# A change to a kernel

A Trainium2 kernel in raw Bass. Each change is traced through the code before it is run; then its result is given, and at the end why.

## The inputs

From the reference program:

~~~python
kernel_name = 'mk_sandwich_d1_jaxref_r8_bdc7f3'
_drawn_inputs = setup_inputs
def setup_inputs(seed: int=0):
    np.random.seed(seed)
    _w = jnp.asarray
    def _L0_attn_setup():
        import jax, jax.numpy as jnp
        import numpy as np
        B, T, C = (64, 32, 128)
        N_HEAD, HEAD_SIZE, KV_RANK = (16, 64, 128)
        BLOCK_SIZE = 32
        key = jax.random.key(seed)
        ks = jax.random.split(key, 5)
        HD = N_HEAD * HEAD_SIZE
        def init(k, shape):
            fan_in = shape[0]
            bound = 1.0 / np.sqrt(fan_in)
            return jax.random.uniform(k, shape, jnp.float32, -bound, bound)
        return {'x': jax.random.normal(ks[0], (B, T, C), jnp.float32), 'w_kv_down': init(ks[1], (C, KV_RANK)), 'w_kv_up': init(ks[2], (KV_RANK, 2 * HD)), 'w_q': init(ks[3], (C, HD)), 'w_out': init(ks[4], (HD, C))}
    _L0_attn_in = _L0_attn_setup()
    def _L0_ffn_setup():
        import jax, jax.numpy as jnp
        import numpy as np
        B, S, D, F, E = (1, 128, 128, 512, 8)
        EPS = 1e-05
        def _sublayer(xs, g, b, W1e, b1e, W2e, b2e):
            mu = jnp.mean(xs, axis=-1, keepdims=True)
            var = jnp.mean(jnp.square(xs - mu), axis=-1, keepdims=True)
            h = (xs - mu) * jax.lax.rsqrt(var + EPS) * g + b
            return xs + jax.nn.relu(h @ W1e.T + b1e) @ W2e.T + b2e
        key = jax.random.key(seed)
        ks = jax.random.split(key, 4)
        x = jax.random.normal(ks[0], (B, S, D), jnp.float32)
        centroids = jax.random.normal(ks[1], (E, D), jnp.float32) * 0.1
        gamma = jnp.ones((E, D), jnp.float32)
        beta = jnp.zeros((E, D), jnp.float32)
        W1 = jax.random.normal(ks[2], (E, F, D), jnp.float32) * 0.02
        b1 = jnp.zeros((E, F), jnp.float32)
        W2 = jax.random.normal(ks[3], (E, D, F), jnp.float32) * 0.02
        b2 = jnp.zeros((E, D), jnp.float32)
        return {'x': x, 'centroids': centroids, 'gamma': gamma, 'beta': beta, 'W1': W1, 'b1': b1, 'W2': W2, 'b2': b2}
    _L0_ffn_in = _L0_ffn_setup()
    _d = {'L0_attn_x': _L0_attn_in['x'], 'L0_attn_w_kv_down': _L0_attn_in['w_kv_down'], 'L0_attn_w_kv_up': _L0_attn_in['w_kv_up'], 'L0_attn_w_q': _L0_attn_in['w_q'], 'L0_attn_w_out': _L0_attn_in['w_out'], 'L0_ffn_centroids': _L0_ffn_in['centroids'], 'L0_ffn_gamma': _L0_ffn_in['gamma'], 'L0_ffn_beta': _L0_ffn_in['beta'], 'L0_ffn_W1': _L0_ffn_in['W1'], 'L0_ffn_b1': _L0_ffn_in['b1'], 'L0_ffn_W2': _L0_ffn_in['W2'], 'L0_ffn_b2': _L0_ffn_in['b2']}
    _x0 = _d['L0_attn_x']
    _d['L0_attn_x'] = jax.random.normal(jax.random.fold_in(jax.random.key(seed), 1), (32, 256, 128), dtype=_x0.dtype)
    del _x0
    return _d
def setup_inputs(seed=0):
    import zlib
    import numpy as np
    out = dict(_drawn_inputs(seed))
    spreads = {'L0_ffn_gamma': (1.0, 0.6),
     'L0_ffn_beta': (0.0, 2.0),
     'L0_ffn_b1': (0.0, 0.755),
     'L0_ffn_b2': (0.0, 0.1)}
    factors = {}
    for name, (base, spread) in spreads.items():
        noise = np.random.default_rng([zlib.crc32(name.encode()), seed]).standard_normal(out[name].shape)
        drawn = base * np.exp(spread * noise) if base else spread * noise
        out[name] = jnp.asarray(drawn.astype(out[name].dtype))
    for name, factor in factors.items():
        out[name] = (out[name] * factor).astype(out[name].dtype)
    return out
~~~

## The kernel

This version passes the check below. Parts that the changes do not touch are left out, as marked.

~~~python
from contextlib import ExitStack
import concourse.bass as bass
from concourse import mybir
ALU = mybir.AluOpType
ACT = mybir.ActivationFunctionType
AX = mybir.AxisListType
F32 = mybir.dt.float32
F32R = mybir.dt.float32r
BF16 = mybir.dt.bfloat16
U32 = mybir.dt.uint32
I32 = mybir.dt.int32
# ... lines 12 to 23 stand in the diff
    ntok, C = x.shape
    T = 256
    NB = ntok // T
    HD = wup.shape[1] // 2
    D = 64
    NH = HD // D
    E = cent_t.shape[1]
    FB = ffn_w.shape[2] // (2 * P)
    PAIRS = NH // 2
    SLOTS = 2 * PAIRS
    ITERS = NB // 2
# ... lines 35 to 41 stand in the diff
        def sb(name, shape, dt=F32):
            return ctx.enter_context(nc.sbuf_tensor(name, shape, dt))
# ... lines 44 to 47 left out
        psT = ps("psT", [P, 2, T])
# ... lines 49 to 59 left out
        gam = sb("gam", [P, E])
        bet = sb("bet", [P, E])
        wx = sb("wx", [P, E, 2 * FB * P + FB + 1])
        B1, W2 = FB * P, FB * P + FB
        ident = sb("ident", [P, P])
        mask = sb("mask", [P, 384])
        before = sb("before", [P, P], BF16)
        onesb = sb("onesb", [P, P], BF16)
        neg_half = sb("neg_half", [P, 2])
        eps_t = sb("eps_t", [P, 2])
# ... lines 70 to 72 left out
        xres = sb("xres", [P, 2, 2, P])
# ... lines 74 to 82 left out
        t_hi = sb("t_hi", [P, 2, 2, T], F32R)
        t_lo = sb("t_lo", [P, 2, 2, T], F32R)
        nmax = sb("nmax", [P, 4, 2, 2])
        rsum = sb("rsum", [P, 4, 2, 2])
# ... lines 87 to 94 stand in the diff
        st2 = sb("st2", [P, 2, 6])
        mv2 = sb("mv2", [P, 2, 2])
# ... lines 97 to 107 stand in the diff
        first = sb("first", [P, 2])
# ... lines 109 to 118 left out
        kv_t = sb("kv_t", [P, 2, HD // P, P])
        names = """w_loaded qo_loaded ffnw_loaded consts_ready kv_done kv_copied ab_done ab_hi_done ab_split
            bias_done bias_added weights_ready
            x_loaded xr_loaded st1_done mv1_done ve1_done rs1_done xn_ready xk_hi_done xn_tr xt_hi_done x_split xk_split
# ... lines 123 to 133 stand in the diff
        cnti = sb("cnti", [P, 2, E], I32)
# ... lines 135 to 138 left out
        tixi = sb("tixi", [P, TILES], I32)
        past = sb("past", [P, TILES, E])
        pastn = sb("pastn", [P, TILES, E])
        texp = sb("texp", [P, TILES])
# ... lines 143 to 170 stand in the diff
        psH = psS[:].rearrange("p b (j t) -> p (b j) t", j=2)
        psN, psY, psO = psU, psT, psZ
# ... lines 173 to 178 stand in the diff
                m0 = eng.snap(it * FU)
# ... lines 180 to 187 stand in the diff
                row = eng.value_load(ends[0:1, e:e + 1], min_val=0, max_val=(e + 1) * REGION - PAD)
                eng.dma_start(rows[bass.ds(row, PAD), :].rearrange("(t p) c -> p t c", p=P),
                              padr[:]).then_inc(S["pad_stored"], 16)
        def ffn_sp(sp):
            sp.wait_ge(S["table_ready"], 1)
            def slot(m0, n0, s, live):
                if not live(0):
                    return
                if live(FU):
# ... lines 197 to 202 stand in the diff
                             ).then_inc(f_loaded[s], 16)
            ffn_phases(sp, slot)
        def ffn_pe(pe):
            mm = nc.tensor.matmul
# ... lines 207 to 280 stand in the diff
            k = [0]
            def link(ins):
                k[0] += 1
                ins.then_inc(S["table_steps"], 1)
                dve.wait_ge(S["table_steps"], k[0])
            dve.wait_ge(S["dest_ready"], NB)
# ... lines 287 to 300 left out
            link(v.tensor_reduce(tpre[:], pastn[:], AX.X, ALU.add))
            link(v.tensor_tensor(trow[:, 0, :], tix[:], tpre[:], ALU.subtract))
            link(v.tensor_scalar(trow[:, 1, :], trow[:, 0, :], float(T), None, ALU.mult))
            link(v.scalar_tensor_tensor(trow[:, 2, :], texp[:], float(REGION), trow[:, 1, :], ALU.mult, ALU.add))
# ... lines 305 to 392 stand in the diff
            if not isinstance(value, int):
                eng.compute_val(value)
            eng.wait_ge(S["x_loaded"], 16)
            eng.wait_ge(what, value)
# ... lines 397 to 399 left out
        def phases(eng, slot):
            for s in range(SLOTS):
                slot(0, 0, s, lambda lag: s >= lag, lambda d: s // PAIRS >= d)
            if ITERS > 2:
                with hinted_loop(eng, 1, ITERS - 1) as it:
                    g0 = eng.snap(it * SLOTS)
# ... lines 406 to 414 left out
        def _(sp):
# ... lines 416 to 421 left out
            for dst_, src in ((wq_s[:], wq_t), (wo_s[:], wo)):
                sp.dma_start(dst_, src).then_inc(S["qo_loaded"], 16)
            for dst_, src in ((cent[:], cent_t), (gam[:], gamma_t), (bet[:], beta_t),
                              (wx[:, 0:E // 2], ffn_w[:, 0:E // 2]), (wx[:, E // 2:], ffn_w[:, E // 2:])):
                sp.dma_start(dst_, src).then_inc(S["ffnw_loaded"], 16)
            sp.wait_ge(S["x_loaded"], 16)
            load_x(xin, 1, 1, S["x_loaded"])
            def slot(g0, b0, s, live, live_b):
                r, db = s % PAIRS, s // PAIRS
                if r == 0 and live_b(-2):
                    sp.wait_ge(S["xn_ready"], b0 + db + 1)
                    sp.wait_ge(S["x_loaded"], 16 * (b0 + db + 2))
                    load_x(xin, db, b0 + db + 2, S["x_loaded"])
                if r == 3 and live_b(1):
# ... lines 436 to 441 stand in the diff
            FFN["sp"](sp)
        @block.tensor
        def _(pe):
            mm = nc.tensor.matmul
# ... lines 446 to 485 left out
            def slot(g0, b0, s, live, live_b):
# ... lines 487 to 588 left out
        def _(act):
            cp = lambda o, i: nc.scalar.activation(o, i, ACT.Copy)
# ... lines 591 to 600 left out
            def xt_top(par):
                cp(xt_hi[:, par, :], psM[:, 0:T]).then_inc(S["xt_hi_done"], 1)
            act.wait_ge(S["xn_tr"], 1)
            xt_top(0)
            def slot(g0, b0, s, live, live_b):
                r, db = s % PAIRS, s // PAIRS
                def exps(q, lag):
                    pb = (s - lag) % 4
                    a, z = QCOLS[q]
                    act.wait_ge(S["nmax_ready"], 2 * (g0 + s - lag) + 1 + q)
                    for h in range(2):
                        last = nc.scalar.activation(prob[:, pb, h, a:z], nscore[:, (s - lag) % 2, h, a:z], ACT.Exp,
# ... lines 613 to 618 stand in the diff
                        act.wait_ge(S["s_ready"], 2 * PAIRS * (b0 + db))
                    xt_top((db + 1) % 2)
                if r == 4 and live_b(2):
                    act.wait_ge(S["f_tr"], b0 + db - 1)
                    cp(ft[:], psM[:, 0:T]).then_inc(S["ft_ready"], 1)
                if r == 6 and live_b(1):
                    act.wait_ge(S["u_done"], PAIRS * (b0 + db))
# ... lines 626 to 639 stand in the diff
                        act.wait_ge(S["s_ready"], 2 * (g0 + s - 1))
                    cp(t_hi[:, s % 2], psT[:]).then_inc(S["t_hi_done"], 1)
                if live(4):
                    act.wait_ge(S["pt_ready"], g0 + s - 3)
                    if live(6):
                        act.wait_ge(S["z_ready"], g0 + s - 5)
                    cp(p_hi[:, s % 2], psP[:, :, 0:384]).then_inc(S["p_hi_done"], 1)
# ... lines 647 to 661 left out
        def _(dve):
            v = nc.vector
            def stats(src, st, st_done):
                for t in range(2):
                    last = v.bn_stats(st[:, t, :], src(t))
                last.then_inc(st_done, 1)
# ... lines 668 to 672 left out
            def normalise(dst_, src, mv, rs, done):
                for t in range(2):
                    last = v.tensor_scalar(dst_(t), src(t), mv[:, t, 0:1], rs(t), ALU.subtract, ALU.mult)
                last.then_inc(done, 1)
# ... lines 677 to 696 left out
            def slot(g0, b0, s, live, live_b):
                misc_early(g0, b0, s, live, live_b)
                route(b0, s, live_b, 0)
                if live(0):
                    dve.wait_ge(S["t_hi_done"], g0 + s + 1)
                    v.tensor_tensor(t_lo[:, s % 2], psT[:], t_hi[:, s % 2].bitcast(F32),
                                    ALU.subtract).then_inc(S["t_split"], 1)
                route(b0, s, live_b, 1)
                if setup_slot(s, live):
                    matrices_rest(2 * s + 2)
                    matrices_rest(2 * s + 3)
                def score_max(q):
                    p1, n1 = (s - 1) % 4, (s - 1) % 2
                    a, z = QCOLS[q]
                    wait_apart(dve, S["s_ready"], 2 * (g0 + s - 1) + 1 + q)
                    for h in range(2):
                        last = v.tensor_tensor_reduce(nscore[:, n1, h, a:z], psQ[q][:, h, :], mask[:, a:z],
                                                      -1.0, -MASKED, ALU.add, ALU.min, nmax[:, p1, h, q:q + 1])
                    last.then_inc(S["nmax_ready"], 1)
                if live(1):
                    score_max(0)
                route(b0, s, live_b, 2)
                if live(4):
                    dve.wait_ge(S["p_hi_done"], g0 + s - 3)
                    v.tensor_tensor(p_lo[:, s % 2], psP[:, :, 0:384], p_hi[:, s % 2].bitcast(F32),
                                    ALU.subtract).then_inc(S["p_split"], 1)
                route(b0, s, live_b, 3)
                if live(1):
                    score_max(1)
                route(b0, s, live_b, 4)
                if live(2):
                    p2 = (s - 2) % 4
                    dve.wait_ge(S["probs_ready"], 2 * (g0 + s - 1))
                    v.reciprocal(rinv[:, p2].rearrange("p h q -> p (h q)"),
                                 rsum[:, p2].rearrange("p h q -> p (h q)")).then_inc(S["rinv_ready"], 1)
                misc_late(g0, b0, s, live, live_b)
                if live(5):
                    dve.wait_ge(S["z_hi_done"], g0 + s - 4)
                    v.tensor_tensor(z_lo[:, (s - 5) % 2], psZ[:], z_hi[:, (s - 5) % 2].bitcast(F32),
                                    ALU.subtract).then_inc(S["z_split"], 1)
            def route(b0, s, live_b, k):
                r, db = s % PAIRS, s // PAIRS
                if r not in (5, 6) or not live_b(2):
                    return
# ... lines 741 to 751 stand in the diff
                            last = v.scalar_tensor_tensor(hitr[:, t, :], scv[:, t, :], best[:, t:t + 1], rev_e[:],
                                                          ALU.is_ge, ALU.mult)
                        last.then_inc(S["argmax_steps"], 1)
                    elif k == 2:
                        dve.wait_ge(S["argmax_steps"], 3 * n + 2)
                        v.tensor_reduce(first[:], hitr[:], AX.X, ALU.max).then_inc(S["argmax_steps"], 1)
                    elif k == 3:
                        dve.wait_ge(S["argmax_steps"], 3 * n + 3)
# ... lines 760 to 762 left out
                else:
                    if k == 4 and db == 0 and not live_b(0):
                        dve.wait_ge(S["dest_steps"], 3 * n + 3)
                        v.tensor_copy(ends[:], base[:, 1 - db, :]).then_inc(S["ends_ready"], 1)
                    if k == 0:
                        dve.wait_ge(S["ranked"], n + 1)
                        v.tensor_tensor(dsv, scv, base[:, db, :].unsqueeze(1).broadcast_to([P, 2, E]), ALU.add)
                        v.tensor_tensor(base[:, 1 - db, :], psM[:, 2 * E:3 * E], base[:, db, :],
                                        ALU.add).then_inc(S["dest_steps"], 1)
                    elif k == 1:
                        dve.wait_ge(S["dest_steps"], 3 * n + 1)
                        v.tensor_tensor(dsel[:], dsv, oh[:], ALU.mult).then_inc(S["dest_steps"], 1)
                    elif k == 2:
                        dve.wait_ge(S["dest_steps"], 3 * n + 2)
                        v.tensor_reduce(dstf[:], dsel[:], AX.X, ALU.add).then_inc(S["dest_steps"], 1)
                    elif k == 3:
                        dve.wait_ge(S["dest_steps"], 3 * n + 3)
# ... lines 780 to 789 stand in the diff
                if r == 2 and live_b(-1):
                    prep_turned((db + 1) % 2, b0 + db + 2)
                if r == 3 and live_b(-2):
# ... lines 793 to 802 stand in the diff
                    dve.wait_ge(S["a_tr"], b0 + db)
                    stats(lambda t: psM[:, t * P:(t + 1) * P], st2, S["st2_done"])
            def misc_late(g0, b0, s, live, live_b):
                r, db = s % PAIRS, s // PAIRS
# ... lines 807 to 813 left out
                    aggregate(st1, mv1, S["st1_done"], S["mv1_done"], 2)
# ... lines 815 to 821 stand in the diff
                    aggregate(st2, mv2, S["st2_done"], S["mv2_done"], b0 + db)
            dve.wait_ge(S["consts_ready"], 1)
            phases(dve, slot)
            FFN["dve"](dve)
        @block.gpsimd
        def _(pool):
            g = nc.gpsimd
            def inv_sqrt(dst_, ve, src, mv_done, ve_done, done, n):
                pool.wait_ge(mv_done, n)
                g.tensor_tensor(ve[:], src, eps_t[:], ALU.add).then_inc(ve_done, 1)
                pool.wait_ge(ve_done, n)
                g.tensor_tensor(dst_, ve[:], neg_half[:], ALU.pow).then_inc(done, 1)
# ... lines 834 to 841 left out
            def step(ins):
                nst[0] += 1
                ins.then_inc(steps, 1)
                pool.wait_ge(steps, nst[0])
# ... lines 846 to 858 left out
            step(g.iota(iota_i[:], [[REGION, E]], base=0, channel_multiplier=0))
            step(g.tensor_copy(base[:, 0, :], iota_i[:]))
            step(g.tensor_copy(regb[:], iota_i[:]))
# ... lines 862 to 867 stand in the diff
            pool.wait_ge(S["pads_ready"], 1)
            pool.dma_start(rows[E * REGION:E * REGION + T, :].rearrange("(t p) c -> p t c", p=P),
                           padr[:, 0:2]).then_inc(S["rows_written"], 16)
            prep_split(0, 1)
            def normalise(dst_, src, mv, rs, done):
                for t in range(2):
                    last = g.tensor_scalar(dst_(t), src(t), mv[:, t, 0:1], rs(t), ALU.subtract, ALU.mult)
                last.then_inc(done, 1)
# ... lines 876 to 882 left out
            def slot(g0, b0, s, live, live_b):
                r, db = s % PAIRS, s // PAIRS
# ... lines 885 to 924 stand in the diff
                    if live_b(1):
                        wait_apart(pool, S["z_ready"], PAIRS * (b0 + db))
                    prep_split((db + 1) % 2, b0 + db + 2)
                if r == 6 and live_b(-2):
                    prep_norm(db, b0 + db + 3)
# ... lines 930 to 939 stand in the diff
           L0_ffn_gamma, L0_ffn_beta, L0_ffn_W1, L0_ffn_b1, L0_ffn_W2, L0_ffn_b2):
# ... lines 941 to 944 left out
    C = shape[-1]
    HD = L0_attn_w_q.shape[1]
    E, F, _ = L0_ffn_W1.shape
# ... lines 948 to 971 left out
~~~

## The check

Each version is built for the chip and then run in the instruction-level simulator with its race detector on. The run must end, and the outputs must be finite and agree with the reference within bounds. A version can fail by a data race, a semaphore race, a deadlock, NaN or inf, wrong values, a read of memory that it has not written, or a refusal by the build. The simulator fills memory that was never written with NaN and refuses most reads of bytes that still belong to an earlier tile.

## Change 1, to the kernel above

~~~diff
--- before.py
+++ after.py
@@ -12,12 +12,10 @@
 P = 128
 EPS = 1e-5
 MASKED = -3.0e38
-C_RSTD = 128
-C_SHIFT = 129
-C_RSTD2 = 130
-C_SCORE = 131
-C_ID = 132
-ROW = 136
+C_GAIN = 128
+C_EPS = 129
+C_ID = 130
+ROW = 132
 NOWHERE = 1 << 20
 QCOLS = ((0, P), (P, 3 * P))
 def block_kernel(nc, x, wd_t, wup, wq_t, wo, cent_t, gamma_t, beta_t, ffn_w, out):
@@ -35,7 +33,6 @@
     PAD = 2 * T
     REGION = ntok + T
     TILES = ntok // T + E - 1
-    TILES += -TILES % 8
     assert C == P and PAIRS == 8 and NB % 2 == 0 and ITERS >= 2
     rows = nc.dram_tensor("routed_rows", [E * REGION + T, ROW], F32, kind="Internal").ap()
     with ExitStack() as ctx:
@@ -87,8 +84,8 @@
         rinv = sb("rinv", [P, 4, 2, 2])
         nscore = sb("nscore", [P, 2, 2, 384])
         prob = sb("prob", [P, 4, 2, 384])
-        p_hi = sb("p_hi", [P, 2, 2, 384], F32R)
-        p_lo = sb("p_lo", [P, 2, 2, 384], F32R)
+        p_both = sb("p_both", [P, 2, 2, 2, 384], F32R)
+        p_hi, p_lo = p_both[:, 0], p_both[:, 1]
         z_hi = sb("z_hi", [P, 2, 2, T], F32R)
         z_lo = sb("z_lo", [P, 2, 2, T], F32R)
         at = sb("at", [P, T])
@@ -97,11 +94,19 @@
         ve2 = sb("ve2", [P, 2])
         rs2 = sb("rs2", [P, 2])
         an = sb("an", [P, 2, P])
+        x1 = sb("x1", [P, 2, 2, P])
         pay = sb("pay", [P, 2, 2, ROW])
         st3 = sb("st3", [P, 2, 6])
         mv3 = sb("mv3", [P, 2, 2])
         ve3 = sb("ve3", [P, 2])
+        rs3 = sb("rs3", [P, 2])
         w3 = sb("w3", [P, 3, 2])
+        rstd2 = sb("rstd2", [P, 2])
+        sq2 = sb("sq2", [P, 2])
+        best = sb("best", [P, 2])
+        ea = sb("ea", [P, 2])
+        ea1 = sb("ea1", [P, 2])
+        alpha = sb("alpha", [P, 2])
         fn = sb("fn", [P, 2, P])
         ft = sb("ft", [P, T])
         hitr = sb("hitr", [P, 2, E])
@@ -123,11 +128,9 @@
             t_ready t_hi_done t_split s_ready nmax_ready probs_ready rinv_ready norm_ready pt_ready p_hi_done p_split
             z_ready z_hi_done z_split u_done u_copied a_tr st2_done mv2_done ve2_done rs2_done a_norm x1_ready
             st3_done mv3_done r3_steps f_ready f_tr ft_ready scored argmax_steps onehot_ready ranked dest_steps
-            dest_ready rows_written"""
+            dest_ready rows_written x1_stored nn_stored exp_done alpha_steps gain_steps gain_ready"""
         S = {n: sem(n) for n in names.split()}
         FU = 8
-        W1W = FB * P + FB
-        WW = W1W + FB * P + 1
         regb = sb("regb", [P, E])
         padr = sb("padr", [P, PAD // P, ROW])
         cnt = sb("cnt", [P, E])
@@ -143,28 +146,30 @@
         tpre = sb("tpre", [P, TILES])
         trow = sb("trow", [P, 3, TILES])
         table = sb("table", [P, TILES, 2], I32)
-        fin = sb("fin", [P, FU, 2, ROW])
-        ff = sb("ff", [P, FU, 2, P])
-        nn = sb("nn", [P, 2, P])
-        nt = sb("nt", [P, 2, T])
-        wst = sb("wst", [P, 4, WW])
-        assert 2 * HD == 2 * FB * T
+        late = prob[:].rearrange("p a h k -> p (a h k)")
+        FIN = FU * 2 * ROW
+        fin = late[:, 0:FIN].rearrange("p (f t c) -> p f t c", f=FU, t=2)
+        gg = late[:, FIN:FIN + 4 * P].rearrange("p (b t c) -> p b t c", b=2, t=2)
+        nt_hi = sb("nt_hi", [P, 2, T], F32R)
+        nt_lo = sb("nt_lo", [P, 2, T], F32R)
+        w1 = sb("w1", [P, E, 2, FB * P], F32R)
+        w1st = p_both[:].rearrange("p m b h k -> p (m b h k)")[:, 0:4 * FB * P].rearrange(
+            "p (b m f) -> p b m f", b=2, m=2)
+        w2st = kv_t[:].rearrange("p (b m) j c -> p b (m j c)", b=2).rearrange("p b (m f) -> p (b m) f", m=2)
+        biases = sb("biases", [P, E, FB + 1])
+        bst = sb("bst", [P, 4, FB + 1])
+        assert 2 * HD == 2 * FB * T and HD // P == 2 * FB
         hid = wup_s[:].rearrange("p (b j t) -> p b j t", b=2, j=FB)
         yt = sb("yt", [P, T])
-        ea = sb("ea", [P, FU, 2])
-        ea1 = sb("ea1", [P, 2])
-        alpha = sb("alpha", [P, FU, 2])
-        gg = sb("gg", [P, 2, 2, P])
         gst = sb("gst", [P, 2, 6])
         carry = sb("carry", [P, 1])
         gmv = sb("gmv", [P, 2, 2, 2])
-        gve = sb("gve", [P, 2])
+        gve = sb("gve", [P, 2, 2])
         grs = sb("grs", [P, 2, 2])
-        on = sb("on", [P, 2, P])
-        res = sb("res", [P, 2, 2, P])
-        for n in """pads_ready pad_stored ends_ready table_steps table_ready wst_ready exp_done nt_ready
-            relu_a relu_d ff_done nn_ready n_tr h_done yt_done yt_ready y_tr alpha_steps g_steps gmv_ready gve_done
-            grs_ready on_ready res_ready""".split():
+        on = sb("on", [P, 2, 2, P])
+        for n in """pads_ready pad_stored ends_ready table_steps table_ready w1_hi_done w1_split w1st_ready w2st_ready
+            nt_hi_done nt_ready relu_a relu_d n_tr h_done yt_done yt_ready y_tr g_steps gmv_ready gve_done
+            grs_ready on_ready""".split():
             S[n] = sem(n)
         f_loaded = [sem(f"f_loaded{i}") for i in range(FU)]
         stored = [sem(f"stored{i}") for i in range(FU)]
@@ -173,6 +178,7 @@
         def hinted_loop(eng, first, end):
             return nc.Fori(first, end, engines=bass.OrderedEngineSet([eng.engine]), hint_back_edge=True)
         def ffn_phases(eng, slot):
+            rest = TILES % FU
             for s in range(FU):
                 slot(0, 0, s, lambda lag: s >= lag)
             with hinted_loop(eng, 1, TILES // FU) as it:
@@ -180,8 +186,11 @@
                 n0 = eng.snap(it * 16)
                 for s in range(FU):
                     slot(m0, n0, s, lambda lag: True)
-            for s in range(5):
-                slot(TILES, TILES // FU * 16, s, lambda lag: s < lag)
+            n = TILES // FU
+            for s in range(FU):
+                slot(n * FU, n * 16, s, lambda lag: s - lag < rest)
+            for s in range(rest + 6 - FU):
+                slot((n + 1) * FU, (n + 1) * 16, s, lambda lag: s + FU - lag < rest)
         def pad(eng, experts):
             eng.wait_ge(S["ends_ready"], 1)
             for e in experts:
@@ -197,6 +206,7 @@
                     sp.wait_ge(stored[s], n0 + n0)
                 row = sp.value_load(table[0:1, bass.ds(m0 + s, 1), 0], min_val=0, max_val=E * REGION)
                 if s == 0 and not live(FU):
+                    sp.wait_ge(S["z_ready"], PAIRS * NB)
                     sp.wait_ge(S["rows_written"], 16 + 32 * NB)
                     sp.wait_ge(S["pad_stored"], 16 * E)
                 sp.dma_start(fin[:, s], rows[bass.ds(row, T), :].rearrange("(t p) c -> p t c", p=P)
@@ -207,74 +217,79 @@
             def slot(m0, n0, s, live):
                 if live(1):
                     pe.wait_ge(S["nt_ready"], m0 + s)
-                    pe.wait_ge(S["wst_ready"], m0 + s)
+                    pe.wait_ge(S["w1st_ready"], m0 + s)
                     if live(2):
                         pe.wait_ge(S["relu_a"], m0 + s - 1)
                         pe.wait_ge(S["relu_d"], m0 + s - 1)
+                    b = (s - 1) % 2
                     for j in range(FB):
-                        last = mm(psH[:, j, :], wst[:, (s - 1) % 4, j * P:(j + 1) * P], nt[:, (s - 1) % 2, :],
-                                  start=True, stop=True)
+                        for n, (m, nt) in enumerate(((1, nt_hi), (0, nt_lo), (0, nt_hi))):
+                            last = mm(psH[:, j, :], w1st[:, b, m, j * P:(j + 1) * P], nt[:, b, :],
+                                      start=(n == 0), stop=(n == 2))
                     last.then_inc(S["h_done"], 1)
                 if live(3):
                     pe.wait_ge(S["yt_ready"], m0 + s - 2)
                     if live(4):
-                        pe.wait_ge(S["g_steps"], 2 * (m0 + s - 3))
+                        pe.wait_ge(S["g_steps"], 2 * (m0 + s - 3) - 1)
                     for t in range(2):
                         last = nc.tensor.transpose(psO[:, t, 0:P], yt[:, t * P:(t + 1) * P], ident[:])
                     last.then_inc(S["y_tr"], 1)
                 if live(0):
-                    pe.wait_ge(S["nn_ready"], m0 + s + 1)
+                    pe.wait_ge(f_loaded[s], n0 + 16)
                     if live(1):
                         pe.wait_ge(S["nt_ready"], m0 + s)
                     for t in range(2):
-                        last = nc.tensor.transpose(psN[:, t * P:(t + 1) * P], nn[:, t, :], ident[:])
+                        last = nc.tensor.transpose(psN[:, t * P:(t + 1) * P], fin[:, s, t, 0:P], ident[:])
                     last.then_inc(S["n_tr"], 1)
                 if live(2):
                     pe.wait_ge(S["relu_a"], m0 + s - 1)
                     pe.wait_ge(S["relu_d"], m0 + s - 1)
+                    pe.wait_ge(S["w2st_ready"], m0 + s - 1)
                     if live(3):
                         pe.wait_ge(S["yt_ready"], m0 + s - 2)
                     for j in range(FB):
-                        a = W1W + j * P
-                        last = mm(psY[:, 0, :], wst[:, (s - 2) % 4, a:a + P], hid[:, s % 2, j, :],
+                        last = mm(psY[:, 0, :], w2st[:, (s - 2) % 4, j * P:(j + 1) * P], hid[:, s % 2, j, :],
                                   start=(j == 0), stop=(j == FB - 1))
                     last.then_inc(S["yt_done"], 1)
             ffn_phases(pe, slot)
         def ffn_act(act):
             act.wait_ge(S["table_ready"], 1)
             act.wait_ge(S["bias_added"], 1)
-            act.wait_ge(S["weights_ready"], 1)
+            act.wait_ge(S["w1_split"], E)
+            act.wait_ge(S["z_ready"], PAIRS * NB)
             def slot(m0, n0, s, live):
+                if live(3):
+                    act.wait_ge(S["yt_done"], m0 + s - 2)
+                    if live(4):
+                        act.wait_ge(S["y_tr"], m0 + s - 3)
+                    nc.scalar.activation(yt[:], psY[:, 0, :], ACT.Identity,
+                                         bias=bst[:, (s - 3) % 4, FB:FB + 1]).then_inc(S["yt_ready"], 1)
                 if live(0):
+                    e = act.value_load(table[0:1, bass.ds(m0 + s, 1), 1], min_val=0, max_val=E - 1)
+                    if live(2):
+                        act.wait_ge(S["h_done"], m0 + s - 1)
+                    nc.scalar.activation(w1st[:, s % 2].rearrange("p m f -> p (m f)"),
+                                         w1[:, bass.ds(e, 1)].rearrange("p a m f -> p (a m f)"),
+                                         ACT.Copy).then_inc(S["w1st_ready"], 1)
+                if live(1):
+                    act.wait_ge(S["h_done"], m0 + s)
+                    act.wait_ge(S["w2st_ready"], m0 + s)
+                    if live(3):
+                        act.wait_ge(S["yt_done"], m0 + s - 2)
+                    for j in range(2):
+                        last = nc.scalar.activation(hid[:, (s - 1) % 2, j, :], psH[:, j, :], ACT.Relu,
+                                                    bias=bst[:, (s - 1) % 4, j:j + 1])
+                    last.then_inc(S["relu_a"], 1)
+                if live(0):
+                    act.wait_ge(S["n_tr"], m0 + s + 1)
+                    cp = lambda o, i: nc.scalar.activation(o, i, ACT.Copy)
+                    cp(nt_hi[:, s % 2, :], psN[:, 0:T]).then_inc(S["nt_hi_done"], 1)
                     if live(4):
                         act.wait_ge(S["yt_done"], m0 + s - 3)
-                        act.wait_ge(S["yt_ready"], m0 + s - 3)
                         act.wait_ge(S["relu_d"], m0 + s - 3)
-                    e = act.value_load(table[0:1, bass.ds(m0 + s, 1), 1], min_val=0, max_val=E - 1)
-                    nc.scalar.activation(wst[:, s % 4, :], wx[:, bass.ds(e, 1), :].rearrange("p a c -> p (a c)"),
-                                         ACT.Copy).then_inc(S["wst_ready"], 1)
-                    act.wait_ge(f_loaded[s], n0 + 16)
-                    nc.scalar.activation(ea[:, s, :], fin[:, s, :, C_SCORE], ACT.Exp,
-                                         scale=-1.0).then_inc(S["exp_done"], 1)
-                    act.wait_ge(S["n_tr"], m0 + s + 1)
-                    if live(2):
-                        act.wait_ge(S["h_done"], m0 + s - 1)
-                    nc.scalar.activation(nt[:, s % 2, :], psN[:, 0:T], ACT.Copy).then_inc(S["nt_ready"], 1)
-                if live(1):
-                    act.wait_ge(S["h_done"], m0 + s)
-                    if live(3):
-                        act.wait_ge(S["yt_done"], m0 + s - 2)
-                    w = wst[:, (s - 1) % 4, :]
-                    for j in range(2):
-                        last = nc.scalar.activation(hid[:, (s - 1) % 2, j, :], psH[:, j, :], ACT.Relu,
-                                                    bias=w[:, FB * P + j:FB * P + j + 1])
-                    last.then_inc(S["relu_a"], 1)
-                if live(2):
-                    act.wait_ge(S["yt_done"], m0 + s - 1)
-                    if live(3):
-                        act.wait_ge(S["y_tr"], m0 + s - 2)
-                    nc.scalar.activation(yt[:], psY[:, 0, :], ACT.Identity,
-                                         bias=wst[:, (s - 2) % 4, WW - 1:WW]).then_inc(S["yt_ready"], 1)
+                    cp(w2st[:, s % 4, :], wx[:, bass.ds(e, 1), W2:W2 + FB * P].rearrange("p a c -> p (a c)"))
+                    cp(bst[:, s % 4, :], biases[:, bass.ds(e, 1), :].rearrange("p a c -> p (a c)")
+                       ).then_inc(S["w2st_ready"], 1)
             ffn_phases(act, slot)
         def ffn_dve(dve):
             v = nc.vector
@@ -305,88 +320,69 @@
             v.tensor_scalar(table[:, :, 0], trow[:, 2, :], float(E * REGION), None, ALU.min)
             v.tensor_scalar(table[:, :, 1], texp[:], float(E - 1), None, ALU.min).then_inc(S["table_ready"], 1)
             def slot(m0, n0, s, live):
-                if live(0):
-                    dve.wait_ge(f_loaded[s], n0 + 16)
-                    for t in range(2):
-                        last = v.tensor_scalar(ff[:, s, t, :], fin[:, s, t, 0:P], fin[:, s, t, C_RSTD:C_RSTD + 1],
-                                               fin[:, s, t, C_SHIFT:C_SHIFT + 1], ALU.mult, ALU.add)
-                    last.then_inc(S["ff_done"], 1)
-                if live(0):
-                    dve.wait_ge(S["ff_done"], m0 + s + 1)
-                    if live(1):
-                        dve.wait_ge(S["n_tr"], m0 + s)
-                    for t in range(2):
-                        last = v.tensor_scalar(nn[:, t, :], ff[:, s, t, :], fin[:, s, t, C_RSTD2:C_RSTD2 + 1], None,
-                                               ALU.mult)
-                    last.then_inc(S["nn_ready"], 1)
+                if live(4):
+                    b, sf = s % 2, (s - 4) % FU
+                    m = m0 + s - 4
+                    dve.wait_ge(S["y_tr"], m + 1)
+                    if live(6):
+                        dve.wait_ge(S["on_ready"], m - 1)
+                    for t in range(2):
+                        last = v.scalar_tensor_tensor(gg[:, b, t, :], psO[:, t, 0:P], fin[:, sf, t, C_GAIN:C_GAIN + 1],
+                                                      fin[:, sf, t, 0:P], ALU.mult, ALU.add)
+                    last.then_inc(S["g_steps"], 1)
+                    dve.wait_ge(S["g_steps"], 2 * m + 1)
+                    for t in range(2):
+                        last = v.bn_stats(gst[:, t, :], gg[:, b, t, :])
+                    last.then_inc(S["g_steps"], 1)
+                    dve.wait_ge(S["g_steps"], 2 * m + 2)
+                    v.tensor_copy(carry[:], gst[:, 0, 0:1])
+                    for t in range(2):
+                        last = v.bn_aggr(gmv[:, b, t, :], gst[:, t, :])
+                    last.then_inc(S["gmv_ready"], 1)
                 if live(1):
                     dve.wait_ge(S["h_done"], m0 + s)
+                    dve.wait_ge(S["w2st_ready"], m0 + s)
                     if live(3):
                         dve.wait_ge(S["yt_done"], m0 + s - 2)
-                    w = wst[:, (s - 1) % 4, :]
                     for j in range(2, FB):
                         last = v.tensor_scalar(hid[:, (s - 1) % 2, j, :], psH[:, j, :],
-                                               w[:, FB * P + j:FB * P + j + 1], 0.0, ALU.add, ALU.max)
+                                               bst[:, (s - 1) % 4, j:j + 1], 0.0, ALU.add, ALU.max)
                     last.then_inc(S["relu_d"], 1)
-                if live(4):
-                    b = s % 2
-                    dve.wait_ge(S["grs_ready"], m0 + s - 3)
-                    if live(5):
-                        dve.wait_ge(S["res_ready"], m0 + s - 4)
-                    for t in range(2):
-                        last = v.tensor_scalar(on[:, t, :], gg[:, b, t, :], gmv[:, b, t, 0:1], grs[:, b, t:t + 1],
+                if live(5):
+                    b = (s - 5) % 2
+                    dve.wait_ge(S["grs_ready"], m0 + s - 4)
+                    if live(7):
+                        dve.wait_ge(stored[(s - 7) % FU], n0 + n0 + (32 if s >= 7 else 0))
+                    for t in range(2):
+                        last = v.tensor_scalar(on[:, b, t, :], gg[:, b, t, :], gmv[:, b, t, 0:1], grs[:, b, t:t + 1],
                                                ALU.subtract, ALU.mult)
                     last.then_inc(S["on_ready"], 1)
-                if live(3):
-                    b, sf = (s - 3) % 2, (s - 3) % FU
-                    m = m0 + s - 3
-                    dve.wait_ge(S["y_tr"], m + 1)
-                    for t in range(2):
-                        last = v.scalar_tensor_tensor(gg[:, b, t, :], psO[:, t, 0:P], alpha[:, sf, t:t + 1],
-                                                      ff[:, sf, t, :], ALU.mult, ALU.add)
-                    last.then_inc(S["g_steps"], 1)
-                if live(3):
-                    dve.wait_ge(S["g_steps"], 2 * m + 1)
-                    for t in range(2):
-                        last = v.bn_stats(gst[:, t, :], gg[:, b, t, :])
-                    last.then_inc(S["g_steps"], 1)
                 if live(0):
-                    dve.wait_ge(S["exp_done"], m0 + s + 1)
-                    v.tensor_scalar(ea1[:], ea[:, s, :], 1.0, None, ALU.add).then_inc(S["alpha_steps"], 1)
-                if live(3):
-                    dve.wait_ge(S["g_steps"], 2 * m + 2)
-                    v.tensor_copy(carry[:], gst[:, 0, 0:1])
-                    for t in range(2):
-                        last = v.bn_aggr(gmv[:, b, t, :], gst[:, t, :])
-                    last.then_inc(S["gmv_ready"], 1)
-                if live(0):
-                    dve.wait_ge(S["alpha_steps"], m0 + s + 1)
-                    v.reciprocal(alpha[:, s, :], ea1[:])
+                    dve.wait_ge(S["nt_hi_done"], m0 + s + 1)
+                    v.tensor_tensor(nt_lo[:, s % 2, :], psN[:, 0:T], nt_hi[:, s % 2, :].bitcast(F32),
+                                    ALU.subtract).then_inc(S["nt_ready"], 1)
             ffn_phases(dve, slot)
         def ffn_pool(pool):
             g = nc.gpsimd
+            pool.wait_ge(S["x1_stored"], 16 * NB)
             def slot(m0, n0, s, live):
                 if live(4):
-                    m, b, sf = m0 + s - 4, (s - 4) % 2, (s - 4) % FU
-                    pool.wait_ge(S["on_ready"], m + 1)
-                    if live(6):
-                        pool.wait_ge(stored[(s - 6) % FU], n0 + n0 + (32 if s >= 6 else 0))
-                    g.tensor_tensor(res[:, b], on[:], fin[:, sf, :, 0:P], ALU.add).then_inc(S["res_ready"], 1)
-                if live(3):
-                    m3, b3 = m0 + s - 3, (s - 3) % 2
-                    pool.wait_ge(S["gmv_ready"], m3 + 1)
-                    g.tensor_tensor(gve[:], gmv[:, b3, :, 1], eps_t[:], ALU.add).then_inc(S["gve_done"], 1)
-                    pool.wait_ge(S["gve_done"], m3 + 1)
-                    g.tensor_tensor(grs[:, b3, :], gve[:], neg_half[:], ALU.pow).then_inc(S["grs_ready"], 1)
-                if live(4):
-                    wait_apart(pool, S["res_ready"], m + 1)
+                    m, b, sf = m0 + s - 4, s % 2, (s - 4) % FU
+                    pool.wait_ge(S["gmv_ready"], m + 1)
+                    g.tensor_tensor(gve[:, b, :], gmv[:, b, :, 1], fin[:, sf, :, C_EPS], ALU.add).then_inc(S["gve_done"], 1)
+                    pool.wait_ge(S["gve_done"], m + 1)
+                    g.tensor_tensor(grs[:, b, :], gve[:, b, :], neg_half[:], ALU.pow).then_inc(S["grs_ready"], 1)
+                if live(5):
+                    m, b, sf = m0 + s - 5, (s - 5) % 2, (s - 5) % FU
+                    wait_apart(pool, S["on_ready"], m + 1)
                     for t in range(2):
                         g.indirect_dma_start(out, bass.IndirectOffsetOnAxis(
-                            ap=fin[:, sf, t, C_ID:C_ID + 1].bitcast(U32), axis=0), res[:, b, t, :], None,
-                            bounds_check=ntok - 1, oob_is_err=False).then_inc(stored[sf], 16)
+                            ap=fin[:, sf, t, C_ID:C_ID + 1].bitcast(U32), axis=0), on[:, b, t, :], None,
+                            bounds_check=ntok - 1, oob_is_err=False,
+                            compute_op=ALU.add).then_inc(stored[sf], 16)
             ffn_phases(pool, slot)
             for i in range(FU):
-                pool.wait_ge(stored[i], TILES // FU * 32)
+                pool.wait_ge(stored[i], (TILES - i + FU - 1) // FU * 32)
         FFN = {"sp": ffn_sp, "pe": ffn_pe, "act": ffn_act, "dve": ffn_dve, "pool": ffn_pool}
         block = ctx.enter_context(nc.Block())
         def wait_apart(eng, what, value):
@@ -436,6 +432,10 @@
                     if live_b(2):
                         sp.wait_ge(S["x1_ready"], b0 + db - 1)
                     load_x(xres, (db - 1) % 2, b0 + db - 1, S["xr_loaded"])
+                if r == 2 and live_b(2):
+                    sp.wait_ge(S["x1_ready"], b0 + db - 1)
+                    sp.dma_start(out[bass.ds((b0 + db - 2) * T, T), :].rearrange("(t p) c -> p t c", p=P),
+                                 x1[:, db]).then_inc(S["x1_stored"], 16)
                 if not live(0) and s == 6:
                     pad(sp, range(0, E // 2))
             phases(sp, slot)
@@ -613,6 +613,10 @@
                                                     bias=nmax[:, pb, h, q:q + 1], scale=-1.0,
                                                     accum_out=rsum[:, pb, h, q:q + 1])
                     last.then_inc(S["probs_ready"], 1)
+                if not live(0) and 1 <= s <= E:
+                    act.wait_ge(S["ffnw_loaded"], 5 * 16)
+                    nc.scalar.activation(w1[:, s - 1, 0, :], wx[:, s - 1, 0:FB * P], ACT.Copy,
+                                         scale=gam[:, s - 1:s]).then_inc(S["w1_hi_done"], 1)
                 if r == 2 and live_b(-1):
                     act.wait_ge(S["xn_tr"], b0 + db + 2)
                     if live_b(1):
@@ -626,14 +630,11 @@
                     if live_b(2):
                         act.wait_ge(S["a_tr"], b0 + db - 1)
                     cp(at[:], psU[:, 0:T]).then_inc(S["u_copied"], 1)
+                if r == 6 and live_b(2):
+                    act.wait_ge(S["argmax_steps"], 3 * (b0 + db) - 5)
+                    nc.scalar.activation(ea[:], best[:], ACT.Exp, scale=-1.0).then_inc(S["exp_done"], 1)
                 if not live(0) and s == 6:
                     pad(act, range(E // 2, E))
-                if not live(0) and s == 7:
-                    act.wait_ge(S["bias_done"], E // 2 + 1)
-                    for e in range(E):
-                        last = nc.scalar.activation(wx[:, e, 0:FB * P], wx[:, e, 0:FB * P], ACT.Copy,
-                                                    scale=gam[:, e:e + 1])
-                    last.then_inc(S["weights_ready"], 1)
                 if live(0):
                     act.wait_ge(S["t_ready"], g0 + s + 1)
                     if live(2):
@@ -741,11 +742,10 @@
                 n = b0 + db - 2
                 scv = psM[:, 0:2 * E].rearrange("p (t e) -> p t e", t=2)
                 dsv = psM[:, 3 * E:5 * E].rearrange("p (t e) -> p t e", t=2)
-                best = pay[:, db, :, C_SCORE]
                 if r == 5:
                     if k == 0:
                         dve.wait_ge(S["scored"], n + 1)
-                        v.tensor_reduce(best, scv, AX.X, ALU.max).then_inc(S["argmax_steps"], 1)
+                        v.tensor_reduce(best[:], scv, AX.X, ALU.max).then_inc(S["argmax_steps"], 1)
                     elif k == 1:
                         dve.wait_ge(S["argmax_steps"], 3 * n + 1)
                         for t in range(2):
@@ -780,10 +780,16 @@
                         v.tensor_copy(dst[:, db, :], dstf[:]).then_inc(S["dest_ready"], 1)
             def misc_early(g0, b0, s, live, live_b):
                 r, db = s % PAIRS, s // PAIRS
+                if not live(0) and 1 <= s <= E:
+                    dve.wait_ge(S["w1_hi_done"], s)
+                    v.scalar_tensor_tensor(w1[:, s - 1, 1, :], wx[:, s - 1, 0:FB * P], gam[:, s - 1:s],
+                                           w1[:, s - 1, 0, :].bitcast(F32), ALU.mult,
+                                           ALU.subtract).then_inc(S["w1_split"], 1)
                 if not live(0) and s == 9:
                     dve.wait_ge(S["bias_done"], E // 2 + 1)
                     b1v = wx[:, :, B1:W2]
-                    v.tensor_tensor(b1v, psT[:, 0, 0:E * FB].rearrange("p (e j) -> p e j", e=E), b1v,
+                    v.tensor_copy(biases[:, :, FB:FB + 1], wx[:, :, W2 + FB * P:W2 + FB * P + 1])
+                    v.tensor_tensor(biases[:, :, 0:FB], psT[:, 0, 0:E * FB].rearrange("p (e j) -> p e j", e=E), b1v,
                                     ALU.add).then_inc(S["bias_added"], 1)
                 if r == 2 and live_b(2):
                     aggregate(st3, mv3, S["st3_done"], S["mv3_done"], b0 + db - 1)
@@ -793,10 +799,6 @@
                     dve.wait_ge(S["xn_ready"], b0 + db + 2)
                     prep_stats(db, b0 + db + 3)
                 if r == 4 and live_b(2):
-                    n = b0 + db - 1
-                    dve.wait_ge(S["r3_steps"], 6 * n - 4)
-                    v.scalar_tensor_tensor(pay[:, db, :, C_SHIFT], mv3[:, :, 0], -1.0, pay[:, db, :, C_RSTD],
-                                           ALU.mult, ALU.mult)
                     v.tensor_copy(pay[:, db, :, C_ID].bitcast(U32), idf[:, db, :])
                     v.tensor_scalar(idf[:, 1 - db, :], idf[:, db, :], float(T), None, ALU.add)
                 if r == 7 and live_b(1):
@@ -815,7 +817,12 @@
                 if r == 1 and live_b(2):
                     n = b0 + db - 1
                     dve.wait_ge(S["x1_ready"], n)
-                    stats(lambda t: pay[:, db, t, 0:P], st3, S["st3_done"])
+                    stats(lambda t: x1[:, db, t, :], st3, S["st3_done"])
+                if r == 6 and live_b(2):
+                    dve.wait_ge(S["exp_done"], b0 + db - 1)
+                    v.tensor_scalar(ea1[:], ea[:], 1.0, None, ALU.add).then_inc(S["alpha_steps"], 1)
+                    dve.wait_ge(S["alpha_steps"], 2 * (b0 + db) - 3)
+                    v.reciprocal(alpha[:], ea1[:]).then_inc(S["alpha_steps"], 1)
                 if r == 3 and live_b(-2):
                     aggregate(st1, mv1, S["st1_done"], S["mv1_done"], b0 + db + 3)
                 if r == 7 and live_b(1):
@@ -862,6 +869,7 @@
             step(g.iota(tixi[:], [[1, TILES]], base=0, channel_multiplier=0))
             step(g.tensor_copy(tix[:], tixi[:]))
             step(g.memset(padr[:], 0.0))
+            step(g.memset(padr[:, :, C_EPS:C_EPS + 1], EPS))
             g.memset(padr[:, :, C_ID:C_ID + 1].bitcast(U32), NOWHERE).then_inc(S["pads_ready"], 1)
             step(g.iota(iota_i[:, 0:2], [[P, 2]], base=0, channel_multiplier=1))
             g.tensor_copy(idf[:, 0, :], iota_i[:, 0:2]).then_inc(S["consts_ready"], 1)
@@ -885,40 +893,40 @@
                 if r == 0 and not live(s + 1) and not live_b(1):
                     prep_rstd(2)
                     prep_norm(1, 2)
-                if live(2):
-                    p2 = (s - 2) % 4
-                    pool.wait_ge(S["rinv_ready"], g0 + s - 1)
-                    for q, (a, z) in enumerate(((0, P), (P, 384))):
-                        pr = prob[:, p2, :, a:z]
-                        last = g.tensor_tensor(pr, pr, rinv[:, p2, :, q:q + 1].broadcast_to([P, 2, z - a]), ALU.mult)
-                    last.then_inc(S["norm_ready"], 1)
                 if r == 0 and live_b(2):
                     inv_sqrt(rs2[:], ve2, mv2[:, :, 1], S["mv2_done"], S["ve2_done"], S["rs2_done"], b0 + db - 1)
                 if r == 1 and live_b(2):
                     n = b0 + db - 1
                     pool.wait_ge(S["a_norm"], n)
                     pool.wait_ge(S["xr_loaded"], 16 * n)
-                    g.tensor_tensor(pay[:, db, :, 0:P], an[:], xres[:, db], ALU.add).then_inc(S["x1_ready"], 1)
+                    g.tensor_tensor(x1[:, db], an[:], xres[:, db], ALU.add).then_inc(S["x1_ready"], 1)
                 k = [6 * (b0 + db - 2) + (0 if r == 2 else 2)]
                 def link(ins):
                     k[0] = k[0] + 1
                     ins.then_inc(S["r3_steps"], 1)
                     pool.wait_ge(S["r3_steps"], k[0])
-                rs3 = pay[:, db, :, C_RSTD]
                 if r == 2 and live_b(2):
                     n = b0 + db - 2
                     pool.wait_ge(S["mv3_done"], n + 1)
                     link(g.tensor_tensor(ve3[:], mv3[:, :, 1], eps_t[:], ALU.add))
-                    g.tensor_tensor(rs3, ve3[:], neg_half[:], ALU.pow).then_inc(S["r3_steps"], 1)
+                    g.tensor_tensor(rs3[:], ve3[:], neg_half[:], ALU.pow).then_inc(S["r3_steps"], 1)
                     wait_apart(pool, S["r3_steps"], 6 * n + 2)
-                    normalise(lambda t: fn[:, t, :], lambda t: pay[:, db, t, 0:P], mv3,
-                              lambda t: pay[:, db, t, C_RSTD:C_RSTD + 1], S["f_ready"])
+                    normalise(lambda t: fn[:, t, :], lambda t: x1[:, db, t, :], mv3,
+                              lambda t: rs3[:, t:t + 1], S["f_ready"])
                 if r == 3 and live_b(2):
                     pool.wait_ge(S["rows_written"], 16 + 32 * (b0 + db - 2))
-                    link(g.tensor_tensor(w3[:, 0, :], mv3[:, :, 1], rs3, ALU.mult))
-                    link(g.tensor_tensor(w3[:, 1, :], w3[:, 0, :], rs3, ALU.mult))
+                    link(g.tensor_tensor(w3[:, 0, :], mv3[:, :, 1], rs3[:], ALU.mult))
+                    link(g.tensor_tensor(w3[:, 1, :], w3[:, 0, :], rs3[:], ALU.mult))
                     link(g.tensor_tensor(w3[:, 2, :], w3[:, 1, :], eps_t[:], ALU.add))
-                    link(g.tensor_tensor(pay[:, db, :, C_RSTD2], w3[:, 2, :], neg_half[:], ALU.pow))
+                    link(g.tensor_tensor(rstd2[:], w3[:, 2, :], neg_half[:], ALU.pow))
+                if r == 4 and live_b(2):
+                    n = b0 + db - 1
+                    wait_apart(pool, S["f_ready"], n)
+                    g.tensor_tensor(pay[:, db, :, 0:P], fn[:], rstd2[:].unsqueeze(2).broadcast_to([P, 2, P]),
+                                    ALU.mult).then_inc(S["nn_stored"], 1)
+                    g.tensor_tensor(sq2[:], rstd2[:], rstd2[:], ALU.mult).then_inc(S["gain_steps"], 1)
+                    pool.wait_ge(S["gain_steps"], 2 * n - 1)
+                    g.tensor_tensor(pay[:, db, :, C_EPS], sq2[:], eps_t[:], ALU.mult).then_inc(S["gain_steps"], 1)
                 if r == 4 and live_b(-2):
                     prep_rstd(b0 + db + 3)
                 if r == 5 and live_b(-1):
@@ -930,10 +938,23 @@
                 if r == 7 and live_b(2):
                     if not live(0) and db == 1:
                         pool.wait_ge(S["pad_stored"], 16 * E)
-                    wait_apart(pool, S["dest_ready"], b0 + db - 1)
+                    n = b0 + db - 1
+                    pool.wait_ge(S["alpha_steps"], 2 * n)
+                    g.tensor_tensor(pay[:, db, :, C_GAIN], rstd2[:], alpha[:], ALU.mult).then_inc(S["gain_ready"], 1)
+                    wait_apart(pool, S["dest_ready"], n)
+                    pool.wait_ge(S["gain_ready"], n)
+                    pool.wait_ge(S["nn_stored"], n)
+                    pool.wait_ge(S["gain_steps"], 2 * n)
                     for t in range(2):
                         g.indirect_dma_start(rows, bass.IndirectOffsetOnAxis(ap=dst[:, db, t:t + 1], axis=0),
                                              pay[:, db, t, :], None).then_inc(S["rows_written"], 16)
+                if live(2):
+                    p2 = (s - 2) % 4
+                    pool.wait_ge(S["rinv_ready"], g0 + s - 1)
+                    for q, (a, z) in enumerate(((0, P), (P, 384))):
+                        pr = prob[:, p2, :, a:z]
+                        last = g.tensor_tensor(pr, pr, rinv[:, p2, :, q:q + 1].broadcast_to([P, 2, z - a]), ALU.mult)
+                    last.then_inc(S["norm_ready"], 1)
             phases(pool, slot)
             FFN["pool"](pool)
 def kernel(L0_attn_x, L0_attn_w_kv_down, L0_attn_w_kv_up, L0_attn_w_q, L0_attn_w_out, L0_ffn_centroids,
~~~

### Trace

1. Hunks in order.
- Constants: row layout becomes `C_GAIN`, `C_EPS`, `C_ID`; `ROW` 136 to 132; the rounding of `TILES` goes (39, not 40).
- Buffers: `p_both` holds `p_hi`/`p_lo`; new `x1`, `rs3`, `rstd2`, `sq2`, `best`, `w1`, `biases`, `bst`, `nt_hi`, `nt_lo`; `ea`, `ea1`, `alpha` move up, `ea` and `alpha` now [P, 2]. `fin` and `gg` alias `prob`, `w1st` aliases `p_both`, `w2st` aliases `kv_t`.
- Semaphores: `x1_stored`, `nn_stored`, `gain_steps`, `gain_ready`, `w1_hi_done`, `w1_split`, `w1st_ready`, `w2st_ready`, `nt_hi_done` are new.
- `ffn_phases`: remainder tiles. The FFN bodies of PE, ACT, DVE and Pool are rewritten, and SP's gains a `z_ready` wait; the final DMA accumulates into `out`.
- Attention slots: SP stores `x1` to `out`; ACT and DVE build `w1`, `ea`, `alpha`; Pool writes a new payload, and its `norm_ready` block moves to the slot's end.

2. Tile counts. `TILES` = 32 + 7 = 39, `rest` = 7, loop trips 1 to 3. In the first tail (base 32), `s - lag < 7` gives tile 38 at s=6 for lag 0, and s=7 only lags of 1 or more. In the second tail (base 40), s=0 serves lag 2 and above, and s=3 serves lag 5 for tile 38; s=4 does nothing. `stored[0]` ends at 5·32 = 160 and `(39-0+7)//8*32` = 160; `stored[7]` ends at 128, as does the formula. SP at base 32 waits for `n0+n0` = 128, four earlier tiles. 39 also bounds the tiles: the sum of ceil(c/256) over 8 experts is at most (8192+2040)/256 = 39.97. Closed.

3. Aliases. `FIN` = 8·2·132 = 2112 floats plus 512 for `gg` is 2624, within 3072 of `prob`. SP waits `z_ready` at `PAIRS * NB` = 256 before the first `fin` load; the z products follow the transposes that read `prob`. `w1st` takes 2048 of the 3072 floats of `p_both`, and ACT also waits for 256. `w2st` is [P,4,512] over kv_t's 2048 floats. Space: about 41.5 KB per partition goes and 41.2 KB comes, so growth cannot overflow.

4. FFN ring, tile s. ACT overwrites `w1st[s % 2]` after `h_done` ≥ m0+s-1, which is tile s-2. `nt_hi[s % 2]` follows `h_done` ≥ m0+s in the same slot, and DVE waits that too before `nt_lo`. `w2st[s % 4]` follows `yt_done` ≥ m0+s-3 (tile s-4); `bst` adds `relu_d`. The removed `yt_ready` wait leaves the question of ACT's own bias read of tile s-4: PE waits `yt_ready` in its slot before `n_tr`, and ACT waits `n_tr` before the copy. Ordered.

5. PSUM. psO is rewritten after `g_steps` ≥ 2(m0+s-3)-1, exactly the first increment of tile s-4. psN is rewritten after `nt_ready`, which follows both the ACT and the DVE read. psH: ACT reads j 0 and 1, DVE j 2 and 3, separate banks; each j's three matmuls finish before the next `start`, so the bit clearing that the Trainium skill's PSUM page describes destroys no open group.

6. Deadlock in the ring: PE slot s needs `g_steps` of tile s-4 from DVE's first block of slot s, which needs `y_tr` from PE slot s-1. DVE's last wait, `nt_hi_done` of tile s, needs `n_tr`, which needs only that first block. DVE `on` of tile s-5 needs `grs_ready` from Pool slot s-1. No cycle. `stored[(s-7) % FU]` at s=7, trip 0 asks 32, the two DMAs of tile 0.

7. Arithmetic. The row carries nn = rstd2·f, gain = rstd2·alpha and eps·rstd2². Then g' = rstd2·(alpha·y + f), and its normalisation with eps·rstd2² equals the old one. Adding it to `x1` already in `out` gives the old sum. Pads carry `NOWHERE` ids and `EPS`, so no division by zero arises. Pool waits `x1_stored` ≥ 16·32 before any accumulation. Each token has one row, and surplus tiles are clamped to `E*REGION`, all pads.

8. Payload. Column 131 is written by no printed line; the earlier layout left 133 to 135 so, and any fill stands in lines left out. `pay[:, db]` is rewritten at r 4 after `rows_written` at r 3. DVE's dropped `r3_steps` wait is covered: `x1_ready` follows the previous block's `rows_written` wait on Pool.

9. Score chain. ACT waits `argmax_steps` ≥ 3(b0+db)-5 = 3n+1, the reduce into `best`. DVE waits `exp_done`, then `alpha_steps` 2n+1; Pool waits 2n+2. `alpha` is rewritten a block later, after DVE has waited `x1_ready`, which Pool issues after the gain product it waited for. Ordered. `w1`: `w1_hi_done` ≥ s orders the split, and ACT waits `w1_split` ≥ 8.

10. `x1` has two buffers. Pool writes with `g.tensor_tensor(x1[:, db], an[:], xres[:, db], ALU.add)` after `a_norm` ≥ n and `xr_loaded` ≥ 16n. SP reads with `sp.dma_start(out[...], x1[:, db]).then_inc(S["x1_stored"], 16)`. Block 0's store leaves x1[0] at SP's r 2; block 2 writes x1[0] sixteen slots later. Is there a wait on the store in between? `x1_stored` is a new name, so unchanged lines cannot wait on it, and the only printed wait is in `ffn_pool`, after the attention. `x1_ready` orders the store behind its own write, not the next write behind the store.

11. Can another semaphore stand in? Pool's write for block 2 waits `xr_loaded` ≥ 48, whose third load SP issues after block 0's store. The DMA page of the Trainium skill says completion is not FIFO per issuing engine, though within one queue of one SDMA engine a later completion implies that earlier descriptors finished reading. That could protect this write-after-read on silicon if both DMAs split over the same engines (both have 128 partitions outermost). No completion semaphore of the store itself is observed, however. Two other DMA sources here are guarded explicitly: `on` by `stored`, Pool's columns of `pay` by `rows_written`.

12. Pool's moved block: `norm_ready` for pair s-2 now comes after the r 7 waits on `alpha_steps` and `dest_ready`, produced in DVE's r 6 slot. DVE slot s needs `p_hi_done` of pair s-4, whose norm is older. No printed cycle.

13. Weighing. Counts, aliases, banks and arithmetic close. What stays open is the reuse of `x1[:, db]` two blocks after a store whose `x1_stored` nobody waits for before that reuse; a detector that orders DMAs only by their own semaphores reports it from block 2 on, while one that credits queue order of reads would not. The forecast is a data race between SP's store of `x1` and Pool's next write, held with moderate confidence.

Verdict before the run: it fails with a data race (chance of passing: 44 in 100).

### Result

The version passed the check. It also gave the right result on a Trainium2 chip.

## Why change 1 passed

A near version failed with a data race:

~~~text
RaceCondition: Single-core race (core 0)
READ(bst) without proper synchronization with prior op WRITE(bst) which is Activation instruction #1960, but this READ is only synchronized with Activation instructions through #1958.
Prior Instruction I-4808 : ACT Activation out=[dt.float32@bst_set:[[20, 128], [1, 5]]] in=[dt.float32@biases_set:R[Activation_tmp_4806][[40, 128], [1, 5]], 0, 1, 0] func=ActivationFunctionType.Copy  update:S[w2st_ready]++1
Current Instruction I-4826 : ACT Activation wait:S[h_done]>=1 out=[dt.float32@wup_s_set:[[2048, 128], [1, 256]]] in=[dt.float32@psS_set:[[1024, 128], [1, 256]], dt.float32@bst_set:[[20, 128], [1, 1]], 1, 0] func=ActivationFunctionType.Relu 
~~~

From that version to this one:

~~~diff
--- before.py
+++ after.py
@@ -165,5 +165,5 @@
         carry = sb("carry", [P, 1])
         gmv = sb("gmv", [P, 2, 2, 2])
-        gve = sb("gve", [P, 2])
+        gve = sb("gve", [P, 2, 2])
         grs = sb("grs", [P, 2, 2])
         on = sb("on", [P, 2, 2, P])
@@ -274,4 +274,5 @@
                 if live(1):
                     act.wait_ge(S["h_done"], m0 + s)
+                    act.wait_ge(S["w2st_ready"], m0 + s)
                     if live(3):
                         act.wait_ge(S["yt_done"], m0 + s - 2)
@@ -324,4 +325,6 @@
                     m = m0 + s - 4
                     dve.wait_ge(S["y_tr"], m + 1)
+                    if live(6):
+                        dve.wait_ge(S["on_ready"], m - 1)
                     for t in range(2):
                         last = v.scalar_tensor_tensor(gg[:, b, t, :], psO[:, t, 0:P], fin[:, sf, t, C_GAIN:C_GAIN + 1],
@@ -367,7 +370,7 @@
                     m, b, sf = m0 + s - 4, s % 2, (s - 4) % FU
                     pool.wait_ge(S["gmv_ready"], m + 1)
-                    g.tensor_tensor(gve[:], gmv[:, b, :, 1], fin[:, sf, :, C_EPS], ALU.add).then_inc(S["gve_done"], 1)
+                    g.tensor_tensor(gve[:, b, :], gmv[:, b, :, 1], fin[:, sf, :, C_EPS], ALU.add).then_inc(S["gve_done"], 1)
                     pool.wait_ge(S["gve_done"], m + 1)
-                    g.tensor_tensor(grs[:, b, :], gve[:], neg_half[:], ALU.pow).then_inc(S["grs_ready"], 1)
+                    g.tensor_tensor(grs[:, b, :], gve[:, b, :], neg_half[:], ALU.pow).then_inc(S["grs_ready"], 1)
                 if live(5):
                     m, b, sf = m0 + s - 5, (s - 5) % 2, (s - 5) % FU
~~~

The nearest edge is ACT's own bias read. In slot s ACT writes `bst[:, s % 4, :]`; in slot s+1 its Relu reads `bias=bst[:, (s - 1) % 4, j:j + 1]`. `h_done` does not cover that write: PE's first matmuls wait for `nt_ready` and `w1st_ready` and, from the second tile on, for the Relus of the tile before (`relu_a`, `relu_d`), and ACT issues the `w2st` and `bst` copies after `nt_hi`. The near version had only the `h_done` wait. Its message names Activation #1960 writing `bst` and a Relu synchronized only through #1958, likely the `nt_hi` copy.

`act.wait_ge(S["w2st_ready"], m0 + s)` closes it, because `w2st_ready` is incremented by the `bst` copy itself. The rule comes from the message: order on ACT's queue does not synchronize a read after a write. The skill's VectorE page reports a similar stale read for a ScalarE accumulator output used as the next scale.

The reuse of `x1` holds too. Block 2's write waits `xr_loaded` for 48, and the third load is issued by SP after block 0's store. The skill's DMA page says that within one queue of one engine a later completion implies earlier descriptors have finished reading. That both transfers use the same engines is likely: the store's outer dimension is 128 partitions, but the body of `load_x` is not printed.

The trace in hindsight. Steps 11 and 13 went wrong. Step 11 found the protection, `xr_loaded` at 48 and finished reads within one queue, then set it aside because "No completion semaphore of the store itself is observed". Reuse of a DMA's source needs only finished reads, which is exactly what the cited sentence grants. That the checker ignores this was assumed, and the guards on `on` and `pay` were used as an analogy instead of a test. The printed `xr_loaded` wait and SP's slot order, store at r 2 and load in the next block's r 3, made a pass the better forecast for this buffer, although `load_x` is not printed.

Step 4 checked when `bst` may be overwritten, but no step checked that ACT's Relu sees the new value; the `w2st_ready` wait in ACT's `live(1)` block was never quoted. Step 3's sum is slightly low: the removed FFN buffers alone come to 41,696 bytes, not about 41.5 KB; the conclusion stands. Step 10's gap is fifteen slots from the store (r 2 to r 1 two blocks on); it is sixteen only from block 0's own write of `x1`.

To carry over. When a buffer is both written and read by one engine, find before the read a wait that covers the write, on its own semaphore or on one that follows it, or an explicit drain. When a DMA's source is reused, a waited later DMA on the same queue and engines can order its finished reads.
